# A change to a kernel

A Trainium2 kernel in raw Bass for eight cores. Each change is traced through the code before it is run; then its result is given, and at the end why.

## The inputs

From the reference program:

~~~python
kernel_name = 'mk_audio_tower_d1_tok_audfeat1024_r4_edd173'
~~~

The reference program's inputs, by name, type and shape, before any split over the cores:

~~~text
x: float32 [128, 250, 256]
L0_tok_w: float32 [256, 256]
L0_attn_time_maa_x: float32 [256]
L0_attn_time_maa_wkvrg: float32 [5, 256]
L0_attn_tm_w1: float32 [256, 160]
L0_attn_tm_w2: float32 [5, 32, 256]
L0_attn_time_decay: float32 [256]
L0_attn_td_w1: float32 [256, 64]
L0_attn_td_w2: float32 [64, 256]
L0_attn_time_faaaa: float32 [16, 16]
L0_attn_Wr: float32 [256, 256]
L0_attn_Wk: float32 [256, 256]
L0_attn_Wv: float32 [256, 256]
L0_attn_Wg: float32 [256, 256]
L0_attn_Wo: float32 [256, 256]
L0_attn_ln_w: float32 [256]
L0_attn_ln_b: float32 [256]
L0_ffn_combine_weights: float32 [2048, 8]
L0_ffn_top_idx: int32 [512, 8]
L0_ffn_W1: float32 [8, 256, 1024]
L0_ffn_b1: float32 [8, 1024]
L0_ffn_W2: float32 [8, 1024, 256]
L0_ffn_b2: float32 [8, 256]
~~~

## The kernel

This version passes the check below. Parts that the changes do not touch are left out, as marked.

~~~python
from contextlib import ExitStack
import concourse.bass as bass
from concourse import mybir
F32 = mybir.dt.float32
I32 = mybir.dt.int32
BF16 = mybir.dt.bfloat16
ALU = mybir.AluOpType
ACT = mybir.ActivationFunctionType
AX_X = mybir.AxisListType.X
P = 128
C = 256
NC = C // P
T = 125
B = 128
NCORES = 8
BL = B // NCORES
EPS = 1e-5
SIZES = (4, 4, 4, 4)
NG = len(SIZES)
assert sum(SIZES) == BL
STARTS = tuple(sum(SIZES[:g]) * T for g in range(NG))
GB = max(SIZES)
GT = GB * T
K = 16
HEADS = P // K
LORA = 32
NMIX = 5
DW = 64
UNITS = NC * K
BATCH = 4
BATCHES = UNITS // BATCH
QUAD = 32
PAIR, KV_RING = 2, 2
VREP_RING, RING, RS_RING = 6, 4, 10
assert K % PAIR == VREP_RING % PAIR == 0
MADE = 6
E, CAP, FF, NTOK = 8, 512, 1024, 2048
NF = FF // P
TPE = CAP // P
HALVES = 2
NH = NF // HALVES
W_RING = 2 * HALVES
EARLY = 5
MOE = "moe"
MSEQ = -(-NTOK // T)
MFULL = MSEQ // NCORES
MT = MFULL * T + NTOK - (MSEQ - 1) * T
MTILES = -(-MT // P)
PLACES = 104
PASSES = -(-MT // PLACES)
assert PLACES <= P
assert MSEQ == NCORES * MFULL + 1 and MT <= STARTS[NG - 2]
COL = {"maa_x": 0, "maa": NC, "decay": NC * 6, "u": NC * 7, "ln_w": NC * 8, "ln_b": NC * 9}
NPAR = NC * 10
AHEAD_SLOT = {"tok0": 0, "tok1": 1, "mean": 4, "var": 7}
AHEAD_STEP = {"gate": 3, "cent": 5, "xn": 9, "sx": 10, "xxx": 11}
DIFF_STEP = 26
FRONT_SLOT = {"m": 12, "m4": 18, "td": 17, "ww0": 19, "ww1": 19, "v0": 18, "v1": 19, "k0": 21, "k1": 22, "r0": 24, "r1": 25,
              **{f"delta{c}{f}": (14, 16, 14, 20, 20)[f] for f in range(NMIX) for c in range(NC)}}
RK_LAG, NOW_LAG, OUT_ADD_LAG = 3, 2, 2
PLACES_STEP = {"place": 19, "turn": 24, "take": 26}
MIX_PART = {0: 0, 2: 1, 1: 2, 3: 0, 4: 1}
MIX_AFTER = {3: "td", 4: "v1"}
LOAD_STEP = 10
GATE_SLOT = {"g0": 1, "g1": 2}
RUK_SLOT = {"ruk0": 3, "ruk1": 8}
TABLE_SLOTS = {**{(n, u): name for n in range(NG) for u, name in ((7, "exp"), (12, "tanh"), (20, "exp"), (31, "tanh"))},
               (NG - 1, 4): "gelu", (NG - 1, 8): "exp", (NG - 1, 12): "gelu", (NG - 1, 29): "gelu", (NG - 1, 31): "gelu",
               (NG, 4): "gelu", (NG, 9): "exp", (NG, 11): "gelu", (NG, 28): "exp", (NG, 29): "gelu", (NG + 1, 8): "exp"}
SCAN_SLOT = {"var0": 27}
TAIL_SLOT = {"var1": 9, "out0": 18, "out1": 20}
TAKE_0, TAKE_1 = 23, 7
NORM_STEP, AFFINE_STEP, GATE_STEP = (2, 12), (3, 13), (5, 15)
YLAG = 5
FRONT_BANKS, TAIL_BANKS = 4, 1
NORM_WALK = 2
NORM_SLOT = {"mean": 22, "var": 25, "turn0": 28, "turn1": 29, "turn2": 30}
EXPERT_AT = [(n * UNITS + u) for n, u in ((NG - 1, 4), (NG - 1, 13), (NG - 1, 28), (NG, 5), (NG, 11), (NG, 16), (NG, 21), (NG, 26))]
PICK_LAG, GATHER_LAG, HALF_LAG, OUT_LAG = -4, -2, 2, 4
LISTS_SLOT, SPREAD_SLOT = (3, 6, 8, 10, 13, 15, 18, 20), 0
LOAD_AT = {(1, 3): 0, (1, 13): 1, (1, 23): 2, (3, 1): 3}
SCATTER_SLOT = {6: (0, 1), 10: (2, 3, 4), 14: (5, 6, 7)}
LAST_WALK = NG + 1
def walks():
    def at(g):
        return g if 0 <= g < NG else None
    return [(at(s + 1), at(s + 1), at(s), at(s - 1)) for s in range(-1, NG + 1)]
def due(n, u, lag):
    return [e for e in range(E) if EXPERT_AT[e] + lag == n * UNITS + u]
def pe_uses(kind):
    uses = []
    for n, (ahead, front, scan, tail) in enumerate(walks()):
        stages = {"front": [(front, FRONT_SLOT), (ahead, AHEAD_SLOT), (scan, GATE_SLOT)],
                  "tail": [(tail, TAIL_SLOT), (scan, RUK_SLOT), (scan, SCAN_SLOT)]}[kind]
        uses += ((n, slot, order, use, g) for order, (g, slots) in enumerate(stages) if g is not None
                       for use, slot in slots.items())
        if kind == "front" and n == NORM_WALK:
            uses += [(n, slot, 3, use, MOE) for use, slot in NORM_SLOT.items()]
    if kind == "front":
        for e in range(PASSES * E):
            for order, (use, lag) in enumerate((("gather", GATHER_LAG), ("h0_", 0), ("h1_", HALF_LAG), ("o", OUT_LAG))):
                if e < E:
                    uses.append((*divmod(EXPERT_AT[e] + lag, UNITS), 4 + order, f"{use}{e}", MOE))
                else:
                    uses.append((len(walks()), e, 4 + order, f"{use}{e}", MOE))
    uses.sort()
    return [(n, slot, use, g) for n, slot, _, use, g in uses]
FRONT_TURN = {(use, g): n for n, (_, _, use, g) in enumerate(pe_uses("front"))}
TAIL_TURN = {(use, g): n for n, (_, _, use, g) in enumerate(pe_uses("tail"))}
def value_of(u):
    return u % BATCH * (K // BATCH) + u % K // BATCH
def lora_rows(f, c):
    slab, strip = {0: (0, 0), 2: (0, 1), 1: (0, 2 + c), 3: (1, 2 * c), 4: (1, 2 * c + 1)}[f]
    return slab, slice(strip * LORA, (strip + 1) * LORA)
LORA_STRIPS = (0, 2, 1, 1, 3, 4, 3, 4)
def wait(eng, sem, value):
    if value > 0:
        eng.wait_ge(sem, value)
def tower(nc, d):
    with ExitStack() as ctx:
        def sb(name, shape, dt=F32):
            return ctx.enter_context(nc.sbuf_tensor(name, shape, dt))
        def ps(name):
            return ctx.enter_context(nc.psum_tensor(name, [P, 512], F32))
        def sem(name):
            return ctx.enter_context(nc.semaphore(name))
        w_tok, w_r, w_k, w_v, w_g, w_o = (sb(n, [P, NC, C]) for n in ("w_tok", "w_r", "w_k", "w_v", "w_g", "w_o"))
        tm_w1 = sb("tm_w1", [P, NC, 2 * P])
        tm_w2 = sb("tm_w2", [P, 2, C])
        td_w1 = sb("td_w1", [P, NC, P])
        td_w2 = sb("td_w2", [P, C])
        head_u = sb("head_u", [P, NC, P])
        head_mean = sb("head_mean", [P, P])
        value_sum = sb("value_sum", [P, K // BATCH, QUAD])
        w_v_sum = sb("w_v_sum", [P, NC * NC, HEADS])
        mean_w = sb("mean_w", [P, P])
        eps4 = sb("eps4", [P, 1])
        eps1 = sb("eps1", [P, 1])
        ahead_buf = sb("ahead_buf", [P, 4 * NC * GT])
        def ahead_part(first, chunks):
            return ahead_buf[:, first * GT:(first + chunks) * GT].rearrange("p (c n) -> p c n", n=GT)
        x_in = ahead_part(0, 2 * NC)
        diff, h2 = x_in[:, 0:NC], x_in[:, NC:2 * NC]
        th = cent = ahead_part(2 * NC, NC)
        sq_xxx = ahead_part(3 * NC, NC)
        h_res = sb("h_res", [P, 3, NC, GT])
        rstd = sb("rstd", [P, GT])
        xn = sb("xn", [P, NC, GB, T + 1])
        sx = sb("sx", [P, NC, GT])
        m_buf = sb("m_buf", [P, 3 * GT])
        m_a, m_b, td_h = (m_buf[:, n * GT:(n + 1) * GT] for n in range(3))
        mixed = sb("mixed", [P, 3, NC, GT])
        rk = m_buf[:, 0:NC * GT].rearrange("p (c n) -> p c n", n=GT)
        w_s = sb("w_s", [P, NC, GB, T])
        k_s = sb("k_s", [P, NC, GT])
        r_s = sb("r_s", [P, 2, NC, GB, T])
        v_f = sb("v_f", [P, NC, GT])
        gate = sb("gate", [P, 2, NC, GT])
        y_now = sb("y_now", [P, NC, GT])
        vrep = sb("vrep", [P, VREP_RING, GT])
        kv = sb("kv", [P, KV_RING, PAIR, GT])
        head_to_value = kv[:, KV_RING - 1, PAIR - 1, 0:P]
        state = sb("state", [P, RING, GT + 1])
        rs = sb("rs", [P, RS_RING, GT])
        y = sb("y", [P, NC, GT])
        y_sq = sb("y_sq", [P, NC, GT])
        params = sb("params", [P, NPAR])
        ident = sb("ident", [P, P])
# ... lines 169 to 183 left out
        weights = sb("weights", [P, W_RING, 2 * NC * FF // HALVES])
# ... lines 185 to 189 left out
        same = flat_weights[:, 0:E * TPE * MT // 2].bitcast(BF16).rearrange("p (t n) -> p t n", n=MT)
# ... lines 191 to 195 left out
        W_PART = NC * FF // HALVES
# ... lines 197 to 226 left out
        lists_stored = sem("lists_stored")
        lists_wide = [sem(f"lists_wide{n}") for n in range(E)]
        spread_made = sem("spread_made")
        outputs_padded = sem("outputs_padded")
        scattered = sem("scattered")
        places_moved = sem("places_moved")
        moe_summed = sem("moe_summed")
        moe_stored = sem("moe_stored")
        tok_ready = sem("tok_ready")
        small_ready = sem("small_ready")
        big_ready = sem("big_ready")
        made = sem("made")
        w_v_summed = sem("w_v_summed")
        w_v_ready = sem("w_v_ready")
        front_filled = [sem(f"front_filled{n}") for n in range(FRONT_BANKS)]
        front_read = [sem(f"front_read{n}") for n in range(FRONT_BANKS)]
        tail_filled = [sem(f"tail_filled{n}") for n in range(TAIL_BANKS)]
        tail_read = [sem(f"tail_read{n}") for n in range(TAIL_BANKS)]
        x_loaded = sem("x_loaded")
# ... lines 246 to 273 left out
        out_dram = d["out"].rearrange("(c p) n -> p c n", p=P)
        def place(use, g):
            if (use, g) in FRONT_TURN:
                turn, n = divmod(FRONT_TURN[use, g], FRONT_BANKS)
                return front_bank[n], turn, front_filled[n], front_read[n]
            turn, n = divmod(TAIL_TURN[use, g], TAIL_BANKS)
            return tail_bank[n], turn, tail_filled[n], tail_read[n]
        def bank_of(use, g):
            return place(use, g)[0]
        def read_sem(use, g):
            return place(use, g)[3]
        def free(eng, use, g):
            _, turn, _, read = place(use, g)
            wait(eng, read, turn)
        def filled(eng, use, g):
            _, turn, fill, _ = place(use, g)
            wait(eng, fill, turn + 1)
        def was_read(eng, use, g):
            _, turn, _, read = place(use, g)
            wait(eng, read, turn + 1)
        def cols(g):
            return MT if g == MOE else SIZES[g] * T
        def by_seq(ap):
            return ap.rearrange("p (b t) -> p b t", t=T)
        def moe_cols(g):
            return min(max(MT - STARTS[g], 0), cols(g))
        def stores(count):
            return sum(moe_cols(g) < cols(g) for g in range(max(count, 0)))
        def rows_of(j):
            return min(P, MT - j * P)
        def load_unit(eng, unit):
            e, half = divmod(unit, HALVES)
            for part in range(2):
                eng.dma_start(weights[:, unit % W_RING, part * W_PART:(part + 1) * W_PART],
                              d["W"][e % E, half, :, part * W_PART:(part + 1) * W_PART]) \
                    .then_inc(w_loaded[unit % W_RING], 16)
        def load_lists(eng, e):
            part, at = wide[e % E]
            lists = d["lists"][e % E].rearrange("a n -> (a n)")
            eng.dma_start(part[:, at:at + 2 * MT], lists.unsqueeze(0).to_broadcast([P, 2 * MT])) \
                .then_inc(lists_wide[e % E], 16)
        def if_overflow(engine):
            engine.wait_ge(flag_ready, 1)
            return engine.If(engine.value_load(overflow[0:1, 0:1], min_val=0, max_val=1) > 0)
        block = ctx.enter_context(nc.Block())
        def each_slot(eng_slot):
            for n, stages in enumerate(walks()):
                for u in range(UNITS):
                    eng_slot(n, u, *stages)
        def load_x(eng, g):
            eng.dma_start(x_in[:, :, 0:cols(g)], x_dram[:, :, STARTS[g]:STARTS[g] + cols(g)]).then_inc(x_loaded, 16)
        def load_square(eng, tile, name, done):
            eng.dma_start(tile[:], d[name].rearrange("(c p) n -> p c n", p=P)).then_inc(done, 16)
        SMALL = 2 + 2 + 4
        def x_f(f):
            return mixed[:, MIX_PART[f]]
        def make_diff(engine, g):
            engine.tensor_tensor(diff[:, :, 0:cols(g)], x_in[:, 0:NC, 0:cols(g)], x_in[:, NC:2 * NC, 0:cols(g)],
                                 ALU.subtract).then_inc(diff_ready, 1)
        def add_xn(engine, f, g):
            for c in range(NC):
                was_read(engine, f"delta{c}{f}", g)
                last = engine.tensor_tensor(by_seq(x_f(f)[:, c, 0:cols(g)]), by_seq(x_f(f)[:, c, 0:cols(g)]),
                                            xn[:, c, 0:SIZES[g], 1:T + 1], ALU.add)
            last.then_inc(xf_added[f], 1)
        def normalise(engine, c, g):
            wait(engine, yrstd_ready, g * NC + c + 1)
            engine.tensor_tensor(y[:, c, 0:cols(g)], y[:, c, 0:cols(g)], y_sq[:, c, 0:cols(g)],
                                 ALU.mult).then_inc(yn_ready, 1)
        def apply_gate(engine, c, g):
            wait(engine, affine_ready, g * NC + c + 1)
            was_read(engine, f"g{c}", g)
            engine.tensor_tensor(y[:, c, 0:cols(g)], y[:, c, 0:cols(g)],
                                 gate[:, g % 2, c, 0:cols(g)], ALU.mult).then_inc(z_ready, 1)
        def finish_y(engine, u, g):
            for c in range(NC):
                if u == NORM_STEP[c]:
                    normalise(engine, c, g)
                if u == GATE_STEP[c]:
                    apply_gate(engine, c, g)
        def make_sx(engine, g):
            for c in range(NC):
                last = engine.tensor_tensor(by_seq(sx[:, c, 0:cols(g)]), xn[:, c, 0:SIZES[g], 0:T],
                                            xn[:, c, 0:SIZES[g], 1:T + 1], ALU.subtract)
            last.then_inc(sx_ready, 1)
        @block.sync
        def _(sp):
# ... lines 361 to 367 left out
            load_square(sp, td_w1, "td_w1", small_ready)
            sp.dma_start(td_w2[:], d["td_w2"]).then_inc(small_ready, 16)
            load_square(sp, w_k, "Wk", big_ready)
            load_square(sp, w_r, "Wr", big_ready)
# ... lines 372 to 375 left out
            def spread_values(u, g):
                c, v = u // K, value_of(u)
                if u % K == 0:
                    sp.wait_ge(v_stored[g % 2][c], 16 * (g // 2 + 1))
                wait(sp, kv_ready, g * UNITS + u - VREP_RING + 1)
                rows = d["v_rows"][g % 2, c, v * HEADS:(v + 1) * HEADS, 0:cols(g)]
                at = (g * UNITS + u) % VREP_RING
                sp.dma_start(vrep[:, at, 0:cols(g)], rows.unsqueeze(0).to_broadcast([K, HEADS, cols(g)])) \
                    .then_inc(vrep_loaded[at], 16)
            def slot(n, u, ahead, front, scan, tail):
                if scan is not None:
                    spread_values(u, scan)
                if n == 0 and u == UNITS - 1:
                    sp.wait_ge(pos_ready, 1)
                    for part, source in enumerate((scale8, pos8)):
                        sp.dma_start(d["lists"][:, part, :], source[:]).then_inc(lists_stored, 16)
            each_slot(slot)
            sp.wait_ge(moe_summed, NC)
# ... lines 394 to 396 left out
        def _(pe):
            pe.wait_ge(made, MADE)
            pe.wait_ge(tok_ready, 16)
            def dense(use, g, weights, moving):
                bank, _, fill, _ = place(use, g)
                free(pe, use, g)
                for i in range(NC):
                    last = nc.tensor.matmul(bank[:, 0:cols(g)], weights(i), moving(i)[:, 0:cols(g)],
                                            start=(i == 0), stop=(i == NC - 1))
                last.then_inc(fill, 1)
            def single(use, g, weights, moving):
                bank, _, fill, _ = place(use, g)
                free(pe, use, g)
                nc.tensor.matmul(bank[:, 0:cols(g)], weights, moving[:, 0:cols(g)], start=True, stop=True) \
                    .then_inc(fill, 1)
            def choose_rows():
                pe.wait_ge(picks_made, E + 1)
                for t in range(E * TPE):
                    if t % TPE == 0:
                        pe.wait_ge(same_ready, t // TPE + 1)
                    last = nc.tensor.matmul(y_ps[0:E, 0:MT], row_of[:, t // TPE, :], same[:, t, :],
                                            start=(t == 0), stop=(t == E * TPE - 1))
                last.then_inc(counted, 1)
            def turn_places():
                pe.wait_ge(pos_ready, 1)
                for j in range(MTILES):
                    rows = slice(j * P, j * P + rows_of(j))
                    nc.tensor.transpose(y_ps[0:rows_of(j), j * E:(j + 1) * E], pos8[:, rows], ident[0:E, 0:E])
                at = MTILES * E
                nc.tensor.transpose(y_ps[0:1, at:at + E], most8[:], ident[0:E, 0:E]).then_inc(turned, 1)
            def norm_use(use, g):
                bank, _, fill, _ = place(use, g)
# ... lines 429 to 437 left out
                else:
# ... lines 439 to 441 left out
                    for i in range(NC):
                        last = nc.tensor.transpose(bank[0:rows_of(j), i * P:(i + 1) * P],
                                                   moe_xn[:, i, j * P:j * P + rows_of(j)], ident[:])
                    last.then_inc(fill, 1)
            def gather(e):
                pe.wait_ge(pick_ready, e + 1)
                if e == 0:
                    for j in range(MTILES):
                        was_read(pe, f"turn{j}", MOE)
                bank, _, fill, _ = place(f"gather{e}", MOE)
                free(pe, f"gather{e}", MOE)
                for i in range(NC):
                    for j in range(MTILES):
                        last = nc.tensor.matmul(bank[:, i * PLACES:(i + 1) * PLACES], x_rows[:, j, i * P:(i + 1) * P],
                                                pick[:, e % 2, j, :], start=(j == 0), stop=(j == MTILES - 1))
                last.then_inc(fill, 1)
            def first_layer(e, half):
                unit, use = e * HALVES + half, f"h{half}_{e}"
                pe.wait_ge(w_loaded[unit % W_RING], 32 * (unit // W_RING + 1))
# ... lines 461 to 463 left out
                for n in range(NH):
                    for i in range(NC):
                        last = nc.tensor.matmul(bank[:, n * PLACES:(n + 1) * PLACES],
                                                w1[:, unit % W_RING, i, n * P:(n + 1) * P],
                                                x_got[:, e % 2, i * PLACES:(i + 1) * PLACES],
                                                start=(i == 0), stop=(i == NC - 1))
                last.then_inc(fill, 1)
            def second_layer(e):
                bank, _, fill, _ = place(f"o{e}", MOE)
                free(pe, f"o{e}", MOE)
                for n in range(NF):
                    if n % NH == 0:
                        was_read(pe, f"h{n // NH}_{e}", MOE)
                    unit = e * HALVES + n // NH
                    last = nc.tensor.matmul(bank[0:PLACES, 0:C], hid[:, n, :], w2[:, unit % W_RING, n % NH, :],
                                            start=(n == 0), stop=(n == NF - 1))
                last.then_inc(fill, 1)
            def scatter(e):
                if e == 0:
# ... lines 483 to 493 left out
            def moe_use(use):
                if use in NORM_SLOT:
                    norm_use(use, MOE)
                elif use.startswith("gather"):
                    gather(int(use[6:]))
                elif use.startswith("h"):
                    first_layer(int(use[3:]), int(use[1]))
                else:
                    second_layer(int(use[1:]))
            def front_use(use, g):
                chunk = int(use[-1]) if use[-1].isdigit() else 0
                out = slice(chunk * P, (chunk + 1) * P)
                if use in ("tok0", "tok1"):
                    wait(pe, diff_ready, g + 1)
                    dense(use, g, lambda i: w_tok[:, i, out], lambda i: diff[:, i, :])
                elif use == "mean":
                    wait(pe, h_ready, g + 1)
                    dense(use, g, lambda i: mean_w[:], lambda i: h2[:, i, :])
                elif use == "var":
                    wait(pe, squared, g + 1)
                    dense(use, g, lambda i: mean_w[:], lambda i: sq_xxx[:, i, :])
                elif use in ("m", "m4"):
                    if g == 0 and use == "m":
                        pe.wait_ge(small_ready, 16 * SMALL)
                    wait(pe, xxx_ready, (g + 1) * NC)
                    first = 0 if use == "m" else P
                    dense(use, g, lambda i: tm_w1[:, i, first:first + P], lambda i: sq_xxx[:, i, :])
                elif use.startswith("delta"):
                    chunk, f = int(use[-2]), int(use[-1])
                    out = slice(chunk * P, (chunk + 1) * P)
                    slab, rows = lora_rows(f, chunk)
                    was_read(pe, ("m", "m4")[slab], g)
                    single(use, g, tm_w2[rows, slab, out], (m_a, m_b)[slab][rows])
                elif use == "td":
                    wait(pe, xf_added[0], g + 1)
                    dense(use, g, lambda i: td_w1[:, i, :], lambda i: x_f(0)[:, i, :])
                elif use in ("ww0", "ww1"):
                    was_read(pe, "td", g)
                    rows = slice(chunk * DW, (chunk + 1) * DW)
                    single(use, g, td_w2[rows, out], td_h[rows])
                else:
                    f, weight = {"k": (1, w_k), "v": (2, w_v), "r": (3, w_r), "g": (4, w_g)}[use[0]]
                    wait(pe, xf_added[f], g + 1)
                    if g == 0:
                        pe.wait_ge(big_ready, 16 * 4)
                        if use[0] == "v":
                            pe.wait_ge(w_v_ready, 1)
                    dense(use, g, lambda i: weight[:, i, out], lambda i: x_f(f)[:, i, :])
            def tail_use(use, g):
                c = int(use[-1])
                if use in ("ruk0", "ruk1"):
                    was_read(pe, f"r{c}", g)
                    single(use, g, head_u[:, c, :], rk[:, c, :])
                elif use in ("var0", "var1"):
                    wait(pe, y_squared, g * NC + c + 1)
                    single(use, g, head_mean[:], y_sq[:, c, :])
                else:
                    wait(pe, z_ready, g * NC + NC)
                    dense(use, g, lambda i: w_o[:, i, c * P:(c + 1) * P], lambda i: y[:, i, :])
            def sum_keys(b, g):
                c, j = divmod(b, K // BATCH)
                wait(pe, rs_ready, g * UNITS + (b + 1) * BATCH)
                if j == 0:
                    wait(pe, y_read, g * NC + c)
                for q in range(BATCH):
                    u = b * BATCH + q
                    last = nc.tensor.matmul(y_ps[q * QUAD:(q + 1) * QUAD, 0:cols(g)], value_sum[:, j, :],
                                            rs[:, (g * UNITS + u) % RS_RING, 0:cols(g)], start=(j == 0),
                                            stop=(j == K // BATCH - 1))
                last.then_inc(y_part, 1)
# ... lines 564 to 594 left out
        def _(dve):
# ... lines 596 to 602 left out
            def set_up():
                dve.wait_ge(small_ready, 16 * SMALL)
                dve.wait_ge(params_ready, 16)
                for c in range(NC):
                    u_col = params[:, COL["u"] + c:COL["u"] + c + 1]
                    nc.vector.tensor_scalar(head_u[:, c, :], head_to_value, u_col, None, ALU.mult)
                nc.vector.tensor_scalar(head_mean[:], head_mean[:], 1.0 / K, None, ALU.mult)
                by_head = w_v[:].rearrange("p i (o v h) -> p (i o) h v", o=NC, h=HEADS)
                nc.vector.tensor_reduce(w_v_sum[:], by_head, AX_X, ALU.add).then_inc(w_v_summed, 1)
                dve.wait_ge(w_v_summed, 1)
                for n in range(NC * NC):
                    total = w_v_sum[:, n].unsqueeze(2).to_broadcast([P, HEADS, K])
                    last = nc.vector.scalar_tensor_tensor(by_head[:, n], total, -1.0 / K, by_head[:, n], ALU.mult,
                                                          ALU.add)
                last.then_inc(w_v_ready, 1)
            def compare_lists(first, last_expert):
                if first == 0:
                    dve.wait_ge(lists_ready, 16 * 4)
                    nc.vector.tensor_copy(idx_f[:], idx[:]).then_inc(count_step, 1)
                    dve.wait_ge(count_step, 1)
                for t in range(first * TPE, last_expert * TPE):
                    last = nc.vector.tensor_scalar(same[:, t, :], ids, idx_f[:, t:t + 1], None, ALU.is_equal)
                    if t % TPE == TPE - 1:
                        last.then_inc(same_ready, 1)
            def place_rows():
                dve.wait_ge(counted, 1)
                count = y_ps[0:E, 0:MT]
                nc.vector.memset(ones8, 1.0).then_inc(count_step, 1)
                nc.vector.tensor_tensor(scale8[:], count, own_w, ALU.mult).then_inc(count_step, 1)
                nc.vector.tensor_scalar(present, count, 1.0, None, ALU.min).then_inc(count_step, 1)
                dve.wait_ge(count_step, 4)
                nc.vector.tensor_tensor_scan(places, ones8, present, 0.0, ALU.mult, ALU.add).then_inc(count_step, 1)
# ... lines 635 to 639 left out
            def take_places():
                nc.vector.memset(pos_t[:], -1.0).then_inc(turned_read, 1)
                dve.wait_ge(turned, 1)
                dve.wait_ge(turned_read, 1)
                for j in range(MTILES):
                    rows = rows_of(j)
                    nc.vector.tensor_copy(pos_t[0:rows, j, :], y_ps[0:rows, j * E:(j + 1) * E])
                at = MTILES * E
                nc.vector.tensor_reduce(most[:], y_ps[0:1, at:at + E], AX_X, ALU.max).then_inc(turned_read, 1)
                dve.wait_ge(turned_read, 2)
                nc.vector.tensor_scalar(overflow[:], most[:], float(PLACES), None, ALU.is_gt).then_inc(flag_ready, 1)
            def make_pick(e):
                if e >= 2:
                    filled(dve, f"gather{e - 2}", MOE)
                nc.vector.tensor_tensor(pick[:, e % 2], slots[:, 0:PLACES].unsqueeze(1).to_broadcast([P, MTILES, PLACES]),
                                        pos_t[:, :, e % E:e % E + 1].to_broadcast([P, MTILES, PLACES]),
                                        ALU.is_equal).then_inc(pick_ready, 1)
            def make_spread(e):
                dve.wait_ge(lists_wide[e % E], 16 * (e // E + 1))
                wait(dve, scattered, e - E + 1)
                nc.vector.scalar_tensor_tensor(spread[:, e % E], pos_wide[e % E], slot_col[:],
                                               scale_wide[e % E], ALU.is_equal, ALU.mult) \
                    .then_inc(spread_made, 1)
            def multiply(u, g):
                count = g * UNITS + u
                for unit in range(count, count + PAIR):
                    wait(dve, vrep_loaded[unit % VREP_RING], 16 * (unit // VREP_RING + 1))
                wait(dve, scanned, count + PAIR - KV_RING * PAIR)
                wait(dve, k_placed, g * NC + u // K + 1)
                keys = k_ps[:, 0:cols(g)].unsqueeze(1).to_broadcast([P, PAIR, cols(g)])
                at = count % VREP_RING
                nc.vector.tensor_tensor(kv[:, count // PAIR % KV_RING, :, 0:cols(g)], vrep[:, at:at + PAIR, 0:cols(g)],
                                        keys, ALU.mult).then_inc(kv_ready, PAIR)
# ... lines 673 to 685 left out
            def take_y(c, g):
                wait(dve, y_part, g * BATCHES + (c + 1) * (K // BATCH))
                if g > 0:
                    filled(dve, "out1", g - 1)
                nc.vector.tensor_tensor(y[:, c, 0:cols(g)], y_ps[:, 0:cols(g)], y_now[:, c, 0:cols(g)],
                                        ALU.add).then_inc(y_read, 1)
            def slot(n, u, ahead, front, scan, tail):
                if n == 0 and u == 0:
                    dve.wait_ge(x_loaded, 16)
                    make_diff(nc.vector, 0)
                    compare_lists(0, EARLY)
                if n == 0 and u == AHEAD_STEP["cent"] + 1:
                    compare_lists(EARLY, E)
                if n == 0 and u == FRONT_SLOT["m"]:
                    set_up()
                if n == 0 and u == PLACES_STEP["take"]:
                    take_places()
                if n == NORM_WALK and u == NORM_SLOT["mean"] + 1:
                    filled(dve, "mean", MOE)
                    dve.wait_ge(counted, 1)
                    mean = bank_of("mean", MOE)[:, 0:MT].unsqueeze(1).to_broadcast([P, NC, MT])
                    nc.vector.tensor_tensor(moe_cent, h_moe[:], mean, ALU.subtract).then_inc(read_sem("mean", MOE), 1)
                if n == NORM_WALK and u == NORM_SLOT["var"] + 2:
# ... lines 709 to 737 left out
                if tail is not None:
# ... lines 739 to 743 left out
                    for c in range(NC):
                        use = f"out{c}"
                        if u == TAIL_SLOT[use] + OUT_ADD_LAG:
                            filled(dve, use, g)
                            wait(dve, res_ready, g + 1)
                            first = moe_cols(g)
                            if first:
                                last = nc.vector.tensor_tensor(
                                    h_moe[:, c, STARTS[g]:STARTS[g] + first], bank_of(use, g)[:, 0:first],
                                    h_res[:, g % 3, c, 0:first], ALU.add)
                            if first < cols(g):
                                last = nc.vector.tensor_tensor(
                                    h_res[:, g % 3, c, first:cols(g)], bank_of(use, g)[:, first:cols(g)],
                                    h_res[:, g % 3, c, first:cols(g)], ALU.add)
                            last.then_inc(read_sem(use, g), 1)
                if front is not None:
                    g = front
                    for f in range(NMIX):
                        if u == FRONT_SLOT[f"delta0{f}"] + 1:
                            for c in range(NC):
                                use = f"delta{c}{f}"
                                maa = params[:, COL["maa"] + f * NC + c:COL["maa"] + f * NC + c + 1]
                                filled(dve, use, g)
                                if f in MIX_AFTER:
                                    filled(dve, MIX_AFTER[f], g)
                                nc.vector.scalar_tensor_tensor(x_f(f)[:, c, 0:cols(g)], bank_of(use, g)[:, 0:cols(g)],
                                                               maa, sx[:, c, 0:cols(g)], ALU.add, ALU.mult) \
                                    .then_inc(read_sem(use, g), 1)
                            if g == 0 and f < 3:
                                add_xn(nc.vector, f, g)
                    if g == 0 and u == PLACES_STEP["place"]:
                        place_rows()
                    for c in range(NC):
                        if u == FRONT_SLOT[f"r{c}"] + RK_LAG:
                            use = f"r{c}"
                            wait(dve, r_copied, g * NC + c + 1)
# ... lines 780 to 836 left out
        def _(pool):
# ... lines 838 to 846 left out
            def read_state(u, g):
                wait(pool, scanned, g * UNITS + u + 1)
                if u == 0:
                    wait(pool, r_copied, g * NC + NC)
                wait(pool, y_part, (g * UNITS + u - RS_RING) // BATCH + 1)
                r = r_s[:, g % 2, u // K, 0:SIZES[g]].rearrange("p b t -> p (b t)")
                nc.gpsimd.tensor_tensor(rs[:, (g * UNITS + u) % RS_RING, 0:cols(g)], r,
                                        state[:, u % RING, 0:cols(g)], ALU.mult) \
                    .then_inc(rs_ready, 1)
            def slot(n, u, ahead, front, scan, tail):
# ... lines 857 to 864 left out
                    if u == DIFF_STEP and g + 1 < NG:
                        wait(pool, x_loaded, 16 * (g + 2))
                        make_diff(nc.gpsimd, g + 1)
                    if u == AHEAD_STEP["sx"] and g > 0:
                        wait(pool, xn_ready, g + 1)
                        make_sx(nc.gpsimd, g)
                if front is not None:
                    g = front
                    for f in range(NMIX):
                        if u == FRONT_SLOT[f"delta0{f}"] + 2 and (g > 0 or f >= 3):
                            add_xn(nc.gpsimd, f, g)
            each_slot(slot)
        @block.scalar
        def _(act):
            def tanh_tables():
                nc.scalar.preload_act_table_set("silu_and_others")
            tanh_tables()
            load_square(act, w_tok, "tok_w", tok_ready)
            act.dma_start(params[:], d["params"]).then_inc(params_ready, 16)
# ... lines 884 to 889 left out
            TABLES = {"tanh": "silu_and_others", "exp": "natural_log_exp_and_others", "gelu": "gelu_apprx_tanh_and_others"}
            act.wait_ge(made, MADE)
            def column(name, c):
                return params[:, COL[name] + c:COL[name] + c + 1]
            def inverse_root(out, use, g, eps, done):
                filled(act, use, g)
                nc.scalar.activation(out, bank_of(use, g)[:, 0:cols(g)], ACT.Ln, bias=eps[:]).then_inc(read_sem(use, g), 1)
                was_read(act, use, g)
                nc.scalar.activation(out, out, ACT.Exp, scale=-0.5).then_inc(done, 1)
            def place_keys(c, g):
                was_read(act, f"k{c}", g)
                wait(act, kv_ready, g * UNITS + c * K)
                nc.scalar.copy(k_ps[:, 0:cols(g)], k_s[:, c, 0:cols(g)]).then_inc(k_placed, 1)
            def place_decays(c, g):
                wait(act, decay_ready, g * NC + c + 1)
                wait(act, scanned, g * UNITS + c * K)
                nc.scalar.copy(w_ps[:, 0:cols(g)], w_s[:, c, 0:SIZES[g]].rearrange("p b t -> p (b t)")) \
                    .then_inc(w_placed, 1)
            def square(c, g):
                wait(act, y_read, g * NC + c + 1)
                wait(act, yn_ready, (g - 1) * NC + c + 1)
                nc.scalar.activation(y_sq[:, c, 0:cols(g)], y[:, c, 0:cols(g)], ACT.Square).then_inc(y_squared, 1)
            def take_rows(e):
                use = f"gather{e}"
                filled(act, use, MOE)
                if e >= 2:
                    filled(act, f"h{HALVES - 1}_{e - 2}", MOE)
                nc.scalar.copy(x_got[:, e % 2, :], bank_of(use, MOE)[:, 0:NC * PLACES]).then_inc(read_sem(use, MOE), 1)
            def gelu(e, half):
                use = f"h{half}_{e}"
                filled(act, use, MOE)
                if e > 0:
                    filled(act, f"o{e - 1}", MOE)
                for n in range(half * NH, (half + 1) * NH):
                    at = n % NH * PLACES
                    last = nc.scalar.activation(hid[:, n, :], bank_of(use, MOE)[:, at:at + PLACES], ACT.Gelu_apprx_tanh,
                                                bias=b1[:, e % E, n:n + 1])
                last.then_inc(read_sem(use, MOE), 1)
            def take_outputs(e):
                filled(act, f"o{e}", MOE)
                act.wait_ge(outputs_padded, 1)
                wait(act, scattered, e - E + 1)
                nc.scalar.copy(o_rows[0:PLACES, e % E, :], bank_of(f"o{e}", MOE)[0:PLACES, 0:C]) \
                    .then_inc(read_sem(f"o{e}", MOE), 1)
            def slot(n, u, ahead, front, scan, tail):
# ... lines 935 to 967 left out
                if tail is not None:
# ... lines 969 to 978 left out
                    if u == TAIL_SLOT["out1"] + OUT_ADD_LAG + 1 and moe_cols(g) < cols(g):
# ... lines 980 to 982 left out
                        act.dma_start(out_dram[:, :, STARTS[g] + first:STARTS[g] + cols(g)],
                                      h_res[:, g % 3, :, first:cols(g)]).then_inc(stored, 16)
                if (n, u) in LOAD_AT:
                    unit = LOAD_AT[n, u]
# ... lines 987 to 998 left out
                for e in due(n, u, GATHER_LAG + 1):
                    take_rows(e)
                for half in range(HALVES):
                    for e in due(n, u, half * HALF_LAG + 1):
                        gelu(e, half)
                for e in due(n, u, OUT_LAG + 1):
                    take_outputs(e)
                    for half in range(HALVES):
                        if e + 2 < E:
                            load_unit(act, (e + 2) * HALVES + half)
                if front is not None:
                    g = front
                    for use, to in (("m", m_a), ("m4", m_b), ("td", td_h)):
                        if u == FRONT_SLOT[use] + 1:
                            filled(act, use, g)
                            nc.scalar.activation(to[:, 0:cols(g)], bank_of(use, g)[:, 0:cols(g)], ACT.Tanh) \
                                .then_inc(read_sem(use, g), 1)
                    if u == FRONT_SLOT["ww0"] + 1:
                        if g > 0:
                            wait(act, w_placed, g * NC)
                            wait(act, scanned, (g - 1) * UNITS + K + 1)
                        for c in range(NC):
                            use = f"ww{c}"
                            filled(act, use, g)
                            nc.scalar.activation(w_s[:, c, 0:SIZES[g], 1:T],
                                                 by_seq(bank_of(use, g)[:, 0:cols(g)])[:, :, 1:T],
                                                 ACT.Exp, bias=column("decay", c)).then_inc(read_sem(use, g), 1)
                        for c in range(NC):
                            was_read(act, f"ww{c}", g)
                            nc.scalar.activation(w_s[:, c, 0:SIZES[g], 1:T], w_s[:, c, 0:SIZES[g], 1:T],
                                                 ACT.Exp, scale=-1.0).then_inc(decay_ready, 1)
                    for c in range(NC):
# ... lines 1031 to 1051 left out
                        if u == FRONT_SLOT[use] + 1:
                            wait(act, rs_ready, (g - 1) * UNITS)
                            filled(act, use, g)
                            nc.scalar.copy(r_s[:, g % 2, c, 0:SIZES[g], 1:T],
                                           by_seq(bank_of(use, g)[:, 0:cols(g)])[:, :, 1:T]).then_inc(r_copied, 1)
                if front is not None and u == UNITS - PAIR:
                    place_keys(0, front)
# ... lines 1059 to 1097 left out
def core_sequences():
    rest = list(range(MSEQ, B))
    cores = []
    for j in range(NCORES):
        own = list(range(j * MFULL, (j + 1) * MFULL)) + ([MSEQ - 1] if j == 0 else [])
        cores.append(own + [rest.pop(0) for _ in range(BL - len(own))])
    return cores
def kernel(**inputs):
    import numpy as np
    import concourse.bacc as bacc
    from concourse.bass_utils import run_bass_kernel_spmd
    def get(name):
        return np.asarray(inputs[name])
    def columns(a):
        return a.reshape(-1, P).T
    attn = "L0_attn_"
    idx = get("L0_ffn_top_idx")
    if idx.dtype.itemsize == 8:
        idx = np.ascontiguousarray(idx).view(np.int32).reshape(CAP, E, 2)[:, :, 0]
    own = np.arange(P)
    by_value = np.arange(C).reshape(NC, HEADS, K).transpose(0, 2, 1).reshape(-1)
    shared = {
        "tok_w": get("L0_tok_w"), "Wr": get(attn + "Wr")[:, by_value], "Wk": get(attn + "Wk")[:, by_value], "Wv": get(attn + "Wv")[:, by_value],
        "Wg": get(attn + "Wg")[:, by_value], "Wo": get(attn + "Wo")[by_value], "tm_w1": get(attn + "tm_w1").reshape(C, NMIX, LORA)[:, LORA_STRIPS, :].reshape(C, 2 * P),
        "tm_w2": get(attn + "tm_w2")[LORA_STRIPS, :, :].reshape(2 * P, C), "td_w1": np.tile(get(attn + "td_w1"), (1, P // DW)),
        "td_w2": np.tile(get(attn + "td_w2")[:, by_value], (P // DW, 1)),
        "params": np.concatenate([columns(get(attn + n)) for n in
                                  ("time_maa_x", "time_maa_wkvrg")]
                                 + [columns(get(attn + n).reshape(-1)[by_value]) for n in
                                    ("time_decay", "time_faaaa", "ln_w", "ln_b")], 1),
        "head_block": (own[:, None] % HEADS == own % HEADS).astype(np.float32),
        "head_to_value": (own[:, None] % HEADS == own % HEADS).astype(np.float32),
        "value_sum": (np.arange(QUAD) == np.arange(K // BATCH)[:, None] * HEADS + (own % HEADS)[:, None, None])
        .astype(np.float32).reshape(P, -1),
        "idx": idx.reshape(TPE, P, E).transpose(1, 2, 0).reshape(P, E * TPE),
        "ident": np.eye(P, dtype=np.float32),
        "slots": np.ascontiguousarray(np.broadcast_to(own.astype(np.float32), (P, P))),
        "slot_col": own.astype(np.float32)[:, None],
        "b1": get("L0_ffn_b1").reshape(E, NF, P).transpose(2, 0, 1).reshape(P, E * NF),
        "b2": get("L0_ffn_b2"),
# ... lines 1138 to 1142 left out
    x, weights = get("x"), get("L0_ffn_combine_weights")
# ... lines 1144 to 1157 left out
    d = {name[3:]: nc.dram_tensor(name, a.shape, mybir.dt.from_np(a.dtype), kind="ExternalInput").ap()
         for name, a in in_maps[0].items()}
    d["v_rows"] = nc.dram_tensor("v_rows", (2, NC, P, GT), F32, kind="Internal").ap()
    d["lists"] = nc.dram_tensor("lists", (E, 2, MT), F32, kind="Internal").ap()
    d["out"] = nc.dram_tensor("out", (C, BL * T), F32, kind="ExternalOutput").ap()
# ... lines 1163 to 1169 left out
~~~

## The check

Each version is built for the chip and then run in the instruction-level simulator with its race detector on. The run must end, and the outputs must be finite and agree with the reference within bounds. A version can fail by a data race, a semaphore race, a deadlock, NaN or inf, wrong values, a read of memory that it has not written, or a refusal by the build. The simulator fills memory that was never written with NaN and refuses most reads of bytes that still belong to an earlier tile. The race detector takes semaphore waits and drains, with what follows from them, as order. Queue order serves between TensorE's matmuls and transposes, except in the row-tile case below; on another engine it does not order a compute instruction's write after an earlier compute instruction's read, whatever the distance. It also counts as data races, when nothing orders them, two engines on one PSUM bank and 32-partition quadrant, reads included; two matmuls from different row tiles of one tiling mode into one bank and quadrant; and two Pool instructions in which different Q7 cores both read or both write the same 16 partitions, the cores being counted from each operand's start partition. A wait on an engine's compute instruction covers its earlier compute instructions. Most reads of SBUF or PSUM bytes last written under another tensor's name are refused, padding included.

## Change 1, to the kernel above

~~~diff
--- before.py
+++ after.py
@@ -55,8 +55,8 @@
 AHEAD_SLOT = {"tok0": 0, "tok1": 1, "mean": 4, "var": 7}
 AHEAD_STEP = {"gate": 3, "cent": 5, "xn": 9, "sx": 10, "xxx": 11}
 DIFF_STEP = 26
-FRONT_SLOT = {"m": 12, "m4": 18, "td": 17, "ww0": 19, "ww1": 19, "v0": 18, "v1": 19, "k0": 21, "k1": 22, "r0": 24, "r1": 25,
-              **{f"delta{c}{f}": (14, 16, 14, 20, 20)[f] for f in range(NMIX) for c in range(NC)}}
+FRONT_SLOT = {"ma": 12, "mb": 13, "mc": 18, "td": 17, "ww0": 20, "ww1": 20, "v0": 18, "v1": 19, "k0": 21, "k1": 22, "r0": 24, "r1": 25,
+              **{f"delta{f}{c}": (14, 16, 15, 19, 23)[f] for f in range(NMIX) for c in range(NC)}}
 RK_LAG, NOW_LAG, OUT_ADD_LAG = 3, 2, 2
 PLACES_STEP = {"place": 19, "turn": 24, "take": 26}
 MIX_PART = {0: 0, 2: 1, 1: 2, 3: 0, 4: 1}
@@ -72,6 +72,7 @@
 TAKE_0, TAKE_1 = 23, 7
 NORM_STEP, AFFINE_STEP, GATE_STEP = (2, 12), (3, 13), (5, 15)
 YLAG = 5
+M_USES = ("ma", "mb", "mc")
 FRONT_BANKS, TAIL_BANKS = 4, 1
 NORM_WALK = 2
 NORM_SLOT = {"mean": 22, "var": 25, "turn0": 28, "turn1": 29, "turn2": 30}
@@ -109,10 +110,9 @@
 TAIL_TURN = {(use, g): n for n, (_, _, use, g) in enumerate(pe_uses("tail"))}
 def value_of(u):
     return u % BATCH * (K // BATCH) + u % K // BATCH
-def lora_rows(f, c):
-    slab, strip = {0: (0, 0), 2: (0, 1), 1: (0, 2 + c), 3: (1, 2 * c), 4: (1, 2 * c + 1)}[f]
-    return slab, slice(strip * LORA, (strip + 1) * LORA)
-LORA_STRIPS = (0, 2, 1, 1, 3, 4, 3, 4)
+LORA_STRIPS = ((0, 2), (1, 3), (4, 4))
+def lora_part(f):
+    return next((part, strips.index(f)) for part, strips in enumerate(LORA_STRIPS) if f in strips)
 def wait(eng, sem, value):
     if value > 0:
         eng.wait_ge(sem, value)
@@ -125,9 +125,9 @@
         def sem(name):
             return ctx.enter_context(nc.semaphore(name))
         w_tok, w_r, w_k, w_v, w_g, w_o = (sb(n, [P, NC, C]) for n in ("w_tok", "w_r", "w_k", "w_v", "w_g", "w_o"))
-        tm_w1 = sb("tm_w1", [P, NC, 2 * P])
-        tm_w2 = sb("tm_w2", [P, 2, C])
-        td_w1 = sb("td_w1", [P, NC, P])
+        tm_w1 = sb("tm_w1", [P, NC, len(LORA_STRIPS) * DW])
+        tm_w2 = sb("tm_w2", [P, len(LORA_STRIPS), C])
+        td_w1 = sb("td_w1", [P, NC, DW])
         td_w2 = sb("td_w2", [P, C])
         head_u = sb("head_u", [P, NC, P])
         head_mean = sb("head_mean", [P, P])
@@ -147,10 +147,10 @@
         rstd = sb("rstd", [P, GT])
         xn = sb("xn", [P, NC, GB, T + 1])
         sx = sb("sx", [P, NC, GT])
-        m_buf = sb("m_buf", [P, 3 * GT])
-        m_a, m_b, td_h = (m_buf[:, n * GT:(n + 1) * GT] for n in range(3))
+        m_parts = sb("m_parts", [P, len(LORA_STRIPS), GT // 2])
+        td_h = sb("td_h", [P, GT // 2])
         mixed = sb("mixed", [P, 3, NC, GT])
-        rk = m_buf[:, 0:NC * GT].rearrange("p (c n) -> p c n", n=GT)
+        rk = sb("rk", [P, NC, GT])
         w_s = sb("w_s", [P, NC, GB, T])
         k_s = sb("k_s", [P, NC, GT])
         r_s = sb("r_s", [P, 2, NC, GB, T])
@@ -324,7 +324,7 @@
             eng.dma_start(x_in[:, :, 0:cols(g)], x_dram[:, :, STARTS[g]:STARTS[g] + cols(g)]).then_inc(x_loaded, 16)
         def load_square(eng, tile, name, done):
             eng.dma_start(tile[:], d[name].rearrange("(c p) n -> p c n", p=P)).then_inc(done, 16)
-        SMALL = 2 + 2 + 4
+        SMALL = 4 + 4
         def x_f(f):
             return mixed[:, MIX_PART[f]]
         def make_diff(engine, g):
@@ -332,7 +332,7 @@
                                  ALU.subtract).then_inc(diff_ready, 1)
         def add_xn(engine, f, g):
             for c in range(NC):
-                was_read(engine, f"delta{c}{f}", g)
+                was_read(engine, f"delta{f}{c}", g)
                 last = engine.tensor_tensor(by_seq(x_f(f)[:, c, 0:cols(g)]), by_seq(x_f(f)[:, c, 0:cols(g)]),
                                             xn[:, c, 0:SIZES[g], 1:T + 1], ALU.add)
             last.then_inc(xf_added[f], 1)
@@ -409,6 +409,26 @@
                 free(pe, use, g)
                 nc.tensor.matmul(bank[:, 0:cols(g)], weights, moving[:, 0:cols(g)], start=True, stop=True) \
                     .then_inc(fill, 1)
+            def dense_halves(use, g, weights, moving):
+                bank, _, fill, _ = place(use, g)
+                free(pe, use, g)
+                half = cols(g) // 2
+                for i in range(NC):
+                    for h in range(2):
+                        last = nc.tensor.matmul(bank[h * DW:(h + 1) * DW, 0:half], weights(i),
+                                                moving(i)[:, h * half:(h + 1) * half], start=(i == 0), stop=(i == NC - 1))
+                last.then_inc(fill, 1)
+            def paired(name, g, weights, moving, height, first):
+                half = cols(g) // 2
+                for c in range(NC):
+                    free(pe, f"{name}{c}", g)
+                for n, (c, h) in enumerate(((0, 0), (1, 1), (1, 0), (0, 1))):
+                    bank, _, fill, _ = place(f"{name}{c}", g)
+                    rows = slice(h * DW + first, h * DW + first + height)
+                    last = nc.tensor.matmul(bank[:, h * half:(h + 1) * half], weights[rows, c * P:(c + 1) * P],
+                                            moving[rows, 0:half], start=True, stop=True)
+                    if n >= NC:
+                        last.then_inc(fill, 1)
             def choose_rows():
                 pe.wait_ge(picks_made, E + 1)
                 for t in range(E * TPE):
@@ -512,25 +532,25 @@
                 elif use == "var":
                     wait(pe, squared, g + 1)
                     dense(use, g, lambda i: mean_w[:], lambda i: sq_xxx[:, i, :])
-                elif use in ("m", "m4"):
-                    if g == 0 and use == "m":
+                elif use in M_USES:
+                    if g == 0 and use == "ma":
                         pe.wait_ge(small_ready, 16 * SMALL)
                     wait(pe, xxx_ready, (g + 1) * NC)
-                    first = 0 if use == "m" else P
-                    dense(use, g, lambda i: tm_w1[:, i, first:first + P], lambda i: sq_xxx[:, i, :])
+                    first = M_USES.index(use) * DW
+                    dense_halves(use, g, lambda i: tm_w1[:, i, first:first + DW], lambda i: sq_xxx[:, i, :])
                 elif use.startswith("delta"):
-                    chunk, f = int(use[-2]), int(use[-1])
-                    out = slice(chunk * P, (chunk + 1) * P)
-                    slab, rows = lora_rows(f, chunk)
-                    was_read(pe, ("m", "m4")[slab], g)
-                    single(use, g, tm_w2[rows, slab, out], (m_a, m_b)[slab][rows])
+                    if chunk == 0:
+                        f = int(use[-2])
+                        part, strip = lora_part(f)
+                        was_read(pe, M_USES[part], g)
+                        paired(f"delta{f}", g, tm_w2[:, part, :], m_parts[:, part, :], LORA, strip * LORA)
                 elif use == "td":
                     wait(pe, xf_added[0], g + 1)
-                    dense(use, g, lambda i: td_w1[:, i, :], lambda i: x_f(0)[:, i, :])
+                    dense_halves(use, g, lambda i: td_w1[:, i, :], lambda i: x_f(0)[:, i, :])
                 elif use in ("ww0", "ww1"):
-                    was_read(pe, "td", g)
-                    rows = slice(chunk * DW, (chunk + 1) * DW)
-                    single(use, g, td_w2[rows, out], td_h[rows])
+                    if chunk == 0:
+                        was_read(pe, "td", g)
+                        paired("ww", g, td_w2, td_h, DW, 0)
                 else:
                     f, weight = {"k": (1, w_k), "v": (2, w_v), "r": (3, w_r), "g": (4, w_g)}[use[0]]
                     wait(pe, xf_added[f], g + 1)
@@ -696,7 +716,7 @@
                     compare_lists(0, EARLY)
                 if n == 0 and u == AHEAD_STEP["cent"] + 1:
                     compare_lists(EARLY, E)
-                if n == 0 and u == FRONT_SLOT["m"]:
+                if n == 0 and u == FRONT_SLOT["ma"]:
                     set_up()
                 if n == 0 and u == PLACES_STEP["take"]:
                     take_places()
@@ -759,9 +779,9 @@
                 if front is not None:
                     g = front
                     for f in range(NMIX):
-                        if u == FRONT_SLOT[f"delta0{f}"] + 1:
+                        if u == FRONT_SLOT[f"delta{f}0"] + 1:
                             for c in range(NC):
-                                use = f"delta{c}{f}"
+                                use = f"delta{f}{c}"
                                 maa = params[:, COL["maa"] + f * NC + c:COL["maa"] + f * NC + c + 1]
                                 filled(dve, use, g)
                                 if f in MIX_AFTER:
@@ -871,7 +891,7 @@
                 if front is not None:
                     g = front
                     for f in range(NMIX):
-                        if u == FRONT_SLOT[f"delta0{f}"] + 2 and (g > 0 or f >= 3):
+                        if u == FRONT_SLOT[f"delta{f}0"] + 2 and (g > 0 or f >= 3):
                             add_xn(nc.gpsimd, f, g)
             each_slot(slot)
         @block.scalar
@@ -1008,10 +1028,11 @@
                             load_unit(act, (e + 2) * HALVES + half)
                 if front is not None:
                     g = front
-                    for use, to in (("m", m_a), ("m4", m_b), ("td", td_h)):
+                    for use, to in (*((use, m_parts[:, part, :]) for part, use in enumerate(M_USES)), ("td", td_h[:])):
                         if u == FRONT_SLOT[use] + 1:
+                            half = cols(g) // 2
                             filled(act, use, g)
-                            nc.scalar.activation(to[:, 0:cols(g)], bank_of(use, g)[:, 0:cols(g)], ACT.Tanh) \
+                            nc.scalar.activation(to[:, 0:half], bank_of(use, g)[:, 0:half], ACT.Tanh) \
                                 .then_inc(read_sem(use, g), 1)
                     if u == FRONT_SLOT["ww0"] + 1:
                         if g > 0:
@@ -1118,8 +1139,9 @@
     by_value = np.arange(C).reshape(NC, HEADS, K).transpose(0, 2, 1).reshape(-1)
     shared = {
         "tok_w": get("L0_tok_w"), "Wr": get(attn + "Wr")[:, by_value], "Wk": get(attn + "Wk")[:, by_value], "Wv": get(attn + "Wv")[:, by_value],
-        "Wg": get(attn + "Wg")[:, by_value], "Wo": get(attn + "Wo")[by_value], "tm_w1": get(attn + "tm_w1").reshape(C, NMIX, LORA)[:, LORA_STRIPS, :].reshape(C, 2 * P),
-        "tm_w2": get(attn + "tm_w2")[LORA_STRIPS, :, :].reshape(2 * P, C), "td_w1": np.tile(get(attn + "td_w1"), (1, P // DW)),
+        "Wg": get(attn + "Wg")[:, by_value], "Wo": get(attn + "Wo")[by_value], "td_w1": get(attn + "td_w1"),
+        "tm_w1": get(attn + "tm_w1").reshape(C, NMIX, LORA)[:, LORA_STRIPS, :].reshape(C, -1),
+        "tm_w2": get(attn + "tm_w2")[np.tile(LORA_STRIPS, (1, P // DW)), :, :].reshape(-1, C),
         "td_w2": np.tile(get(attn + "td_w2")[:, by_value], (P // DW, 1)),
         "params": np.concatenate([columns(get(attn + n)) for n in
                                   ("time_maa_x", "time_maa_wkvrg")]
~~~

### Trace

**1. Inventory, in the diff's order.**
- FRONT_SLOT: `m`, `m4` become `ma` 12, `mb` 13, `mc` 18. `ww` moves to 20. Deltas are renamed `delta{f}{c}` at slots 14, 16, 15, 19, 23.
- `M_USES` added; `lora_rows` replaced by `lora_part`; `LORA_STRIPS` is now three pairs.
- SBUF: `tm_w1` [P,2,192], `tm_w2` [P,3,256], `td_w1` [P,2,64]. `m_buf` is split into `m_parts` [P,3,250], `td_h` [P,250] and a separate `rk` [P,2,500].
- `SMALL = 4 + 4`; `add_xn` uses the new names.
- TensorE: new `dense_halves` and `paired`; `front_use` calls them for `ma/mb/mc`, `td`, deltas and `ww`.
- VectorE and Pool: renamed slots and uses. ScalarE: Tanh on half the columns.
- Host: `tm_w1`, `tm_w2`, `td_w1` are packed differently.

**2. Host packing against SBUF.** Indexing with ((0,2),(1,3),(4,4)) gives `tm_w1` shape (C,3,2,32), so 192 columns, and `first = M_USES.index(use) * DW` is 0, 64, 128. For `tm_w2`, the tile gives (0,2,0,2), (1,3,1,3), (4,4,4,4), so 384 rows, and part `c` receives rows 128c onwards. Feature 2 is `lora_part` (0,1): rows 32:64 and 96:128 of part 0, both strip 2. Feature 3 is (1,1), feature 4 is (2,0). The rows match. `SMALL` remains 8.

**3. `dense_halves`.** With cols 500, half is 250. For i=0 the writes are `bank[0:64, 0:250]` and `bank[64:128, 0:250]`, with `weights(i)` [128,64]. Does the second `start` clear the first group's bits? The Trainium skill's PSUM page limits the cleared region to the bank and the quadrants written: quadrants 0-1 for h=0, 2-3 for h=1. The groups are disjoint, and i=1 adds to each. All contractions use 128 rows, so no different row tiles arise. The single increment comes on the last matmul, which covers the earlier ones. This is sound.

**4. Tanh and its destination.** ScalarE waits `filled`, reads all 128 partitions × 250 columns, both halves being written, and writes `m_parts[:, part, 0:250]`. TensorE deltas wait `was_read(pe, M_USES[part], g)`. For the write after read in the next group: `filled(ma, g+1)` follows the previous group's delta matmuls in TensorE's queue, so waiting on it covers them. The same holds for `mb`, `mc` and `td_h`. `rk` has its own bytes now; its writer lies in left-out lines, but its former sharing with the tanh outputs disappears, which removes a hazard instead of adding one.

**5. Bank turns.** The sort is by slot, order, then name. At slot 14 this gives `delta00, delta01`; at 15, `delta20, delta21`; at 19, `delta30, delta31, v1`; at 20, `ww0, ww1`. Pairs are adjacent, so issuing both when chunk is 0 skips over no intervening use. The pair takes two of four banks, and `free` is called for both before the first matmul. Each awaited reader belongs to an earlier use. No cycle is visible: VectorE reads delta f one slot later, with `MIX_AFTER` waiting on `td` (17) and `v1` (19), both before deltas 3 (19) and 4 (23) are consumed. For delta3, `td` precedes it in the queue.

**6. `mixed` reuse.** Feature 3 overwrites part 0 after `td`; feature 4 overwrites part 1 after `v1`, at slot 24. `r0` at 24 needs feature 3, added at slot 21. `g0` in the next walk needs feature 4, added at 25. `v0` at 18 needs feature 2, added by slot 17. `k0` at 21 needs feature 1, added by 18. All producers precede consumers.

**7. `paired`, by hand.** Take `delta00`, `delta01`, with `first` 0 and `height` 32, after both `free` calls and no further wait:
- n=0, (c0,h0): rows 0:32, bank of c0, columns 0:250.
- n=1, (c1,h1): rows 64:96, bank of c1, columns 250:500.
- n=2, (c1,h0): rows 0:32, bank of c1, columns 0:250, incrementing c1's fill.
- n=3, (c0,h1): rows 64:96, bank of c0, columns 250:500, incrementing c0's fill.

Each output is `bank[:, ...]`, all four quadrants. Are n=1 and n=2 ordered? They use row tiles 64 and 0 of the same 32-row mode, and write one bank. Disjoint columns do not help, because the conflict is by bank and quadrant. Queue order does not serve across row tiles of one tiling mode that write one bank and quadrant. n=2 shares a row tile only with n=0, and n=1 only with n=3, so neither chain links n=1 to n=2. No semaphore wait separates them. The skill's PSUM page says that two writes from different row tiles of one tiling mode into one bank and quadrant raise a collision, with wrong sums possible for small outputs. Physically, n=0 and n=1 start a few nanoseconds apart and run together, so n=2 can start while n=1 drains. n=0 and n=3, both in c0's bank, are likewise not linked.

**8. Could the interleave rescue it?** The order keeps banks apart for the first two and the last two matmuls, yet the middle two are adjacent and share c1's bank. The former `single` had one matmul per bank turn, so a bank's next writer came after a reader's wait. That separation is what is gone. `ww` repeats the fault in 64-row mode: rows 64:128 then 0:64 into `ww1`'s bank.

**9. Other checks.** Moving and stationary operands start on the same partition (0, 32, 64 or 96), which is legal. In bytes, `m_buf` 6000 becomes 3000+1000+4000, growth 2000; `tm_w1` −512, `tm_w2` +1024, `td_w1` −512 cancel. The total cannot be formed from the printed lines. Table slots: Tanh at 13, 14, 18, 19 and Exp at 21 stay on the intended sides of the switches at 12 and 20.

**10. Weighing.** The arithmetic, packing and bank turns hold. The unordered pair in step 7 occurs in the first delta use of group 0, on every schedule. Values would probably be right in a sequential simulation, so the detector's finding should come first: a PSUM race between row tiles.

Verdict before the run: it fails with a data race (chance of passing: 10 in 100).

### Result

The version failed with a data race.

~~~text
PsumBankConflict: PSUM bank conflict (core 0): PE WRITE(front3) and the earlier PE WRITE(front3) both use PSUM bank 3, partitions 0-31, and nothing orders them: the earlier instruction is PE instruction #50 and engine PE is only synchronized with PE instructions through #44. PSUM collision: two Tensor Engine matmuls from different row tiles (stationary operands at SBUF partitions 64 and 0, tiling mode 32x128) write the same PSUM bank quadrant (partitions 0-127 and 0-127) without ordering. The PE array runs different row tiles of one tiling mode concurrently; on trn2 this is NRT error 1004 (PSUM_COLLISION) at 4 or more fp32 columns per matmul and silently wrong sums at 1-2 columns.
Prior Instruction I-405 :  PE Matmult out=[dt.float32@front3_set+250:[[512, 128], [1, 250]]] in=[dt.float32@m_parts_set+48000:[[750, 32], [1, 250]], dt.float32@tm_w2_set+49280:[[768, 32], [1, 128]]] start_tensor_calc=True stop_tensor_calc=True tile_size=(32, 128) tile_position=(64, 0) 
Current Instruction I-406 :  PE Matmult out=[dt.float32@front3_set:[[512, 128], [1, 250]]] in=[dt.float32@m_parts_set:[[750, 32], [1, 250]], dt.float32@tm_w2_set+128:[[768, 32], [1, 128]]] start_tensor_calc=True stop_tensor_calc=True tile_size=(32, 128) tile_position=(0, 0)  update:S[front_filled3]++1
~~~

## Trying a fix

Step 7 found this fault: I-405 is `delta01`'s n=1, row tile 64, columns from 250, I-406 is n=2, row tile 0; both write `front3`, bank 3. PE is synchronized only through #44, before #50. `ww` repeats it. A wait between the two couples orders every bank's two writers.

~~~diff
--- before.py
+++ after.py
@@ -244,4 +244,5 @@
         tail_read = [sem(f"tail_read{n}") for n in range(TAIL_BANKS)]
         x_loaded = sem("x_loaded")
+        couple_done = sem("couple_done")
         diff_ready = sem("diff_ready")
         gated = sem("gated")
@@ -419,4 +420,5 @@
                                                 moving(i)[:, h * half:(h + 1) * half], start=(i == 0), stop=(i == NC - 1))
                 last.then_inc(fill, 1)
+            couples = []
             def paired(name, g, weights, moving, height, first):
                 half = cols(g) // 2
@@ -428,4 +430,8 @@
                     last = nc.tensor.matmul(bank[:, h * half:(h + 1) * half], weights[rows, c * P:(c + 1) * P],
                                             moving[rows, 0:half], start=True, stop=True)
+                    if n == NC - 1:
+                        couples.append(name)
+                        last.then_inc(couple_done, 1)
+                        pe.wait_ge(couple_done, len(couples))
                     if n >= NC:
                         last.then_inc(fill, 1)
~~~

The wait on n=1 covers n=0 as well, so n=2 and n=3 follow both earlier writers. The count grows by one per call, to 24 over four groups, and each wait follows its own increment, so it cannot deadlock. One semaphore is added. The remaining risk is a later fault in left-out lines, or the unprinted space and semaphore totals; bank turns, packing and reuse recount cleanly. Chance of passing: 86 in 100.

The patched version passed the check.

The run confirms that, with the wait, the check reports no race, for the deltas and for `ww`; the patched version was not run on a chip. The patch cures the fault: `pe.wait_ge(couple_done, len(couples))` waits for n=1's completion, which covers n=0. It gives up the overlap between the first couple and the second, while the row tiles of each couple may still run together.

## Why change 1 failed

Different row tiles of one tiling mode may not write one bank and quadrant unordered, and disjoint columns do not help. The rule stands in the message and on the Trainium skill's PSUM page, by which a chip at 250 columns would raise error 1004. Before the change, `single` wrote each bank once per turn, and the bank's next writer first waited in `free` for the reader.

The trace in hindsight. Step 7 decided it: it ran the four matmuls by hand and found n=1 and n=2 in chunk 1's bank with no wait between them.

Recounted and holding: half 250, 384 rows of `tm_w2`, growth of 2000 bytes, and the slots in steps 5 and 6.

The first run reports the first delta pair alone. It leaves the n=0/n=3 pair (step 7) and the 64-row repeat in `ww1`'s bank (step 8) unreported. The patched version's wait inside `paired` covers both.

Step 4 left `rk`'s writer to left-out lines. Step 10's remark on values was a guess, which no run tested.

To carry over. When a change splits one TensorE output into several matmuls whose operands start at different SBUF partitions, list each one's row tile and PSUM bank. Two matmuls from different row tiles of one tiling mode that write the same bank and quadrant must be ordered, for instance by a wait on the first one's completion, even for disjoint columns.
